# A change to a kernel

A Trainium2 kernel in raw Bass. Each change is traced through the code before it is run; then its result is given, and at the end why.

## The inputs

From the reference program:

~~~python
kernel_name = 'mk_gnn_resnorm_d1_gnn_r8_9aa351'
~~~

The reference program's inputs, by name, type and shape:

~~~text
x: float32 [4096, 512]
src: int32 [131072]
dst: int32 [131072]
edge_attr_8: float32 [131072, 8]
L0_gnn_Wq: float32 [512, 512]
L0_gnn_bq: float32 [512]
L0_gnn_Wk: float32 [512, 512]
L0_gnn_bk: float32 [512]
L0_gnn_Wv: float32 [512, 512]
L0_gnn_bv: float32 [512]
L0_gnn_Wo: float32 [512, 512]
L0_gnn_bo: float32 [512]
L0_gnn_ln1_g: float32 [512]
L0_gnn_ln1_b: float32 [512]
L0_gnn_ln2_g: float32 [512]
L0_gnn_ln2_b: float32 [512]
L0_gnn_W1: float32 [512, 1024]
L0_gnn_b1: float32 [1024]
L0_gnn_W2: float32 [1024, 512]
L0_gnn_b2: float32 [512]
~~~

## The kernel

This version passes the check below. Parts that the changes do not touch are left out, as marked.

~~~python
from contextlib import ExitStack
import concourse.bass as bass
from concourse import mybir
F32 = mybir.dt.float32
BF16 = mybir.dt.bfloat16
I32 = mybir.dt.int32
I16 = mybir.dt.int16
ALU = mybir.AluOpType
ACT = mybir.ActivationFunctionType
AX = mybir.AxisListType
P = 128
HEADS = 8
GROUP = 8
SUB = GROUP // 2
STREAMS = 8
SIDE = STREAMS // 2
REC = 12
LO = 64
# ... lines 19 to 27 left out
SEED = float(0x5F3759DF - (1 << 31))
WHOLE = 12582912.0
NO_COL = 1 << 20
def layer_kernel(nc, x, src, dst, edge_bias, Wq, bq, Wk, bk, Wv, bv, Wo, bo, ln1_g, ln1_b,
                 ln2_g, ln2_b, W1, b1, W2, b2, out):
    L, C = x.shape
# ... lines 34 to 36 left out
    NT = L // P
    KT = C // P
    HT = HID // P
    HI = L // LO
    COLS = E // P
    STEPS = COLS // STREAMS
    SPI = STEPS // NT
    TB = COLS // P
    RPP = L // P
    NAREA = (E // GROUP + 6 * L) // PEEL
    NBLK = NAREA * PEEL
    SH = SUB * HEADS
# ... lines 49 to 54 stand in the diff
    srcT = nc.dram_tensor("srcT", [COLS, P], I16, kind="Internal").ap()
    hiT = nc.dram_tensor("hiT", [COLS, P], I16, kind="Internal").ap()
# ... lines 57 to 63 stand in the diff
    x_rows = nc.dram_tensor("x_rows", [L, 2 * C], F32, kind="Internal").ap()
    kv = nc.dram_tensor("kv", [L, 2 * C], F32, kind="Internal").ap()
    blocks = records.rearrange("(n g) r -> n (g r)", g=GROUP)
    areas = records.rearrange("(n g) r -> n (g r)", g=FRONT)
    with ExitStack() as ctx:
        def sb(name, shape, dt=F32):
            return ctx.enter_context(nc.sbuf_tensor(name, shape, dt))
        def sem(name):
            return ctx.enter_context(nc.semaphore(name))
        HALF = GROUP * 2 * C
        region_a = sb("region_a", [P, RING * HALF])
        KV = [region_a[:, r * HALF:(r + 1) * HALF].rearrange("p (s c) -> p s c", s=GROUP) for r in range(RING)]
        pos_a = [0]
        def early(words):
            v = region_a[:, pos_a[0]:pos_a[0] + words]
            pos_a[0] += words
            return v
        edge_sb = early(COLS * HEADS)
        src_f, hi_f = (early(COLS) for _ in range(2))
        hi_b, lo_b = (early(COLS // 2).bitcast(BF16) for _ in range(2))
        int_a, int_b, dst_i = (early(COLS).bitcast(I32) for _ in range(3))
        x_in = early(C)
        srcb = [early(STREAMS * P // 2).bitcast(I16) for _ in range(2)]
# ... lines 87 to 93 stand in the diff
        Wqkv = region_b[:, 0:3 * KT * C].rearrange("p (w k n) -> p w k n", w=3, k=KT)
        keys_all = region_b[:, 3 * KT * C:3 * KT * C + L]
        Wo_sb = region_b[:, 0:KT * C].rearrange("p (k n) -> p k n", k=KT)
        W1_sb = region_b[:, KT * C:KT * C + KT * HID].rearrange("p (k n) -> p k n", k=KT)
        W2_sb = region_b[:, KT * C + KT * HID:].rearrange("p (k n) -> p k n", k=HT)
        REGION_C = 17536
        region_c = sb("region_c", [P, REGION_C])
        pos_c = [0]
        def part(words):
            v = region_c[:, pos_c[0]:pos_c[0] + words]
            pos_c[0] += words
            return v
        hitT = [part(SIDE * P) for _ in range(2)]
        sel = part(STREAMS * LO)
        eq = part(STREAMS * P // 2).bitcast(BF16)
        table_sb = part(SIDE * LO)
        greater = part(L // 2).bitcast(BF16)
        pad_rec = part(PADN * REC).rearrange("p (k r) -> p k r", k=PADN)
        hist_f = part(SIDE * LO)
        hist = part(STREAMS * LO)[0:HI, :].rearrange("h (s l) -> h s l", s=STREAMS)
        start_tab = part(STREAMS * LO)[0:HI, :].rearrange("h (s l) -> h s l", s=STREAMS)
        bias_bf = part(3 * C // 2).bitcast(BF16)[0:3, :]
        bias_c, bias_f, bias_r = (part(3 * KT).rearrange("p (w k) -> p w k", w=3) for _ in range(3))
        bias_cut = part(9 * KT // 2).bitcast(BF16).rearrange("p (i w k) -> p i w k", i=3, w=3)
        bo_all, b2_all, xb_row = part(C), part(C), part(2 * C)
        hi_oh = [part(STREAMS * HI // 2).bitcast(BF16).rearrange("p (l s) -> p l s", s=STREAMS) for _ in range(2)]
        lo_oh = [part(STREAMS * LO // 2).bitcast(BF16).rearrange("p (l s) -> p l s", s=STREAMS) for _ in range(2)]
        bins = part(STREAMS * LO // 2).bitcast(BF16).rearrange("p (l s) -> p l s", s=STREAMS)
        zeros_bf = part(STREAMS * LO // 2).bitcast(BF16)
        tri, triT, shifted = part(P), part(P), part(P)
        iota_i = part(P).bitcast(I32)
        deg, width, cum, blk, ones_lo, rid_f, key_w = (part(LO)[0:HI, :] for _ in range(7))
# ... lines 126 to 133 stand in the diff
        used_sort = pos_c[0]
        pos_c[0] = 0
        row_q = part(2 * C)
        rec_all = part(4 * FRONT * REC).rearrange("p (s r) -> p s r", r=REC)
        x_w = part(2 * C)
        acc, turned_in, turned_out = part(C), part(C), part(C)
        att, z2n = turned_in, turned_in
        attT, z2T = turned_out, turned_out
        s_w, z2, out_w = part(C), part(C), part(C)
        th, hT = part(HID // 2), part(HID)
        prods = part(GROUP * C).rearrange("p (s c) -> p s c", s=GROUP)
        vw = part(GROUP * C).rearrange("p (s c) -> p s c", s=GROUP)
        scT_sb, vT_sb = part(2 * P), part(C)
        assert max(used_sort, pos_c[0]) <= REGION_C
        pos_i = [sb(f"pos_i{i}", [P, STREAMS], I32) for i in range(2)]
        part_i = sb("part_i", [P, 1], I32)
        part_f = sb("part_f", [P, 1])
        side_i = sb("side_i", [P, 1], I32)
        side_f = sb("side_f", [P, 1])
        ones_bf = sb("ones_bf", [3, P], BF16)
        ident = sb("ident", [P, P])
        fold = sb("fold", [P, SH])
        quarter_f = sb("quarter_f", [P, 1])
        quarter_i = sb("quarter_i", [P, 1], I32)
        eps_t = sb("eps_t", [P, 1])
        offs = sb("offs", [HI, 1])
        ng_f = sb("ng_f", [NT, 1])
        ng_i = sb("ng_i", [NT, 1], I32)
# ... lines 162 to 172 left out
        row_all = sb("row_all", [P, NT, 4])
        row_w = sb("row_w", [P, 4])
        row_l = sb("row_l", [P, 4])
        row_x = sb("row_x", [P, 1], I32)
        page = sb("page", [P, 1])
        past = sb("past", [P, 1])
        area_i = sb("area_i", [P, 1], I32)
        cols = [sb(f"cols{r}", [P, GROUP], I32) for r in range(RING)]
        out_idx = sb("out_idx", [P, 1], I32)
        sc = sb("sc", [P, GROUP + 1, HEADS])
        pr = sb("pr", [P, GROUP + 2, HEADS])
        m_run = sb("m_run", [P, HEADS])
        l_run = sb("l_run", [P, HEADS])
        l_inv = sb("l_inv", [P, HEADS])
        singles = [ctx.enter_context(nc.psum_tensor(f"bank{i}", [P, 512], F32)) for i in range(4)]
        wide_ps = [ctx.enter_context(nc.psum_tensor(f"wide{b}", [P, 2, 512], F32)) for b in range(2)]
        bank = [singles[0], wide_ps[1][:, 0, :], singles[1], singles[2], singles[3], wide_ps[0][:, 0, :], wide_ps[0][:, 1, :], wide_ps[1][:, 1, :]]
# ... lines 190 to 195 stand in the diff
        wo_ps, y_ps = bank[3], bank[4]
        h_ps = bank[5:7]
        names = """kv00 kv01 kv02 kv03 kv10 kv11 kv12 kv13 kv20 kv21 kv22 kv23 more_loaded rec_loaded src_loaded edges_loaded weights_loaded consts_a pad_ready
# ... lines 199 to 205 stand in the diff
            att_sb wo_done z2_ready z2_turned z2_sb h_done0 h_done1 h_act0 h_act1 h_ready0 h_ready1 y_done y_taken out_ready out_sent consts_c
            s_ready quiet restarted pool_held dve_held sp_held""".split()
        S = {n: sem(n) for n in names}
        SRCB = [S["srcb0"], S["srcb1"]]
        SCAT = [S["scat0"], S["scat1"]]
        DMA_COUNTS = [S[f"kv{r}{pair}"] for r in range(RING) for pair in range(PAIRS)] + [S["more_loaded"]]
        H_ACT, H_READY = [S["h_act0"], S["h_act1"]], [S["h_ready0"], S["h_ready1"]]
        H_DONE = [S["h_done0"], S["h_done1"]]
        LANDED = [S[f"landed{pair}"] for pair in range(PAIRS)]
        V_READY = [S[f"v_pair{pair}"] for pair in range(PAIRS)]
        SUMMED = [S[f"summed{pair}"] for pair in range(PAIRS)]
# ... lines 217 to 219 left out
        def load_count(eng, t):
            return eng.value_load(n_groups[0:1, bass.ds(t, 1)], min_val=3, max_val=NBLK)
# ... lines 222 to 231 left out
        def _(sp):
# ... lines 233 to 243 left out
            for to, b in ((bo_all, bo), (b2_all, b2)):
                sp.dma_start(to, b.rearrange("(a n) -> a n", a=1).broadcast_to([P, C])).then_inc(S["weights_loaded"], 16)
# ... lines 246 to 255 left out
            sp.dma_start(row_info.rearrange("(h l) w -> h (l w)", h=HI),
                         info_w[:, :, :].rearrange("h l w -> h (l w)")).then_inc(S["info_out"], 16)
# ... lines 258 to 263 left out
            sp.dma_start(info_sb[:, :, :], row_info.rearrange("(p j) w -> p j w", p=P)).then_inc(S["keys_loaded"], 16)
            sp.dma_start(key_col[:, :], row_key.rearrange("(p j) -> p j", p=P)).then_inc(S["keys_loaded"], 16)
            sp.dma_start(keys_all, row_key.rearrange("(a n) -> a n", a=1).broadcast_to([P, L])).then_inc(S["keys_loaded"], 16)
# ... lines 267 to 271 left out
            def load_chunks(st, b):
                sp.wait_ge(S["srcb_used"], st + 1)
                sp.dma_start(srcb[b], chunk[bass.ds(st, 1), :].broadcast_to([P, STREAMS * P])).then_inc(SRCB[b], 16)
                for side in range(2):
                    of = slice(side * SIDE * P, (side + 1) * SIDE * P)
                    sp.dma_start(hib[b][side * HI:(side + 1) * HI, :], chunk_hi[bass.ds(st, 1), of].broadcast_to([HI, SIDE * P])).then_inc(SRCB[b], 16)
# ... lines 278 to 280 left out
            with tiles(sp) as it:
                sp.wait_ge(S["xb_ready"], it + 1)
                sp.dma_start(x_rows[bass.ts(it, P), :], xb_row).then_inc(S["x_out"], 16)
                for j in range(2, SPI):
                    load_chunks(it * SPI + j, j % 2)
                with sp.If(it < NT - 1):
                    nxt = nc.s_assert_within(it + 1, 1, NT - 1, skip_runtime_bounds_check_because="the If has it < NT - 1")
                    nxt = sp.snap(nxt)
                    sp.wait_ge(S["z1_ready"], it + 1)
                    sp.dma_start(x_in, x[bass.ts(nxt, P), :]).then_inc(S["x_loaded"], 16)
                    for b in range(2):
                        load_chunks(nxt * SPI + b, b)
                sp.wait_ge(S["qkv_sb"], it * 3 + 3)
# ... lines 294 to 303 stand in the diff
            sp.wait_ge(S["phase1_pe"], 1)
            sp.wait_ge(S["phase1_dve"], 1)
            sp.dma_start(Wo_sb, Wo.rearrange("(k p) n -> p k n", p=P)).then_inc(S["weights2"], 16)
            sp.dma_start(W1_sb, W1.rearrange("(k p) n -> p k n", p=P)).then_inc(S["weights2"], 16)
            sp.dma_start(W2_sb, W2.rearrange("(k p) n -> p k n", p=P)).then_inc(S["weights2"], 16)
            sp.wait_ge(S["ng_out"], 16)
            ring, since, need, n_resets = (sp.alloc_register(f"sp_{name}") for name in ("ring", "since", "need", "resets"))
            for r in (ring, since, need, n_resets):
                sp.reg_mov(r, 0)
            def arrived(r):
                if r == 0:
                    with sp.If(sp.snap(since) >= RESET_AT):
# ... lines 316 to 338 left out
        def _(pool):
# ... lines 340 to 344 left out
            pool.iota(rid_i[:, :], pattern=[[1, LO]], base=0, channel_multiplier=LO).then_inc(S["consts_a"], 1)
            pool.memset(pad_rec[:, :, 0:HEADS], PAD_BIAS).then_inc(S["pad_ready"], 1)
            pool.memset(pad_rec[:, :, HEADS:HEADS + 1].bitcast(I32), NO_COL).then_inc(S["pad_ready"], 1)
            pool.memset(pad_rec[:, :, HEADS + 1:REC], 0.0).then_inc(S["pad_ready"], 1)
            pool.memset(rec_w[0][:, :, HEADS + 1:REC], 0.0).then_inc(S["consts_c"], 1)
            pool.memset(rec_w[1][:, :, HEADS + 1:REC], 0.0).then_inc(S["consts_c"], 1)
            pool.memset(region_a[:, used_early:], 0.0).then_inc(S["consts_c"], 1)
            pool.wait_ge(S["consts_c"], 3)
            pool.wait_ge(S["table_cleared"], 16 * (NBLK * GROUP // (P * PADN)))
            with tiles(pool) as it:
                for j in range(SPI):
                    hold(S["pos_ready"], it * SPI + j + 1)
                    hold(S["rec_ready"], it * SPI + j + 1)
# ... lines 358 to 367 stand in the diff
            pool.wait_ge(S["x_out"], 16 * NT)
            pool.wait_ge(S["phase1_dve"], 1)
# ... lines 370 to 376 stand in the diff
            for r in (groups, ring, side, off, late, pages, since, n_resets, n_late, n_row, n_sent):
                pool.reg_mov(r, 0)
            pool.reg_mov(now, 1)
            def take_rows(to, of):
                pool.tensor_copy(to, of).then_inc(S["row_ready"], 1)
                pool.reg_add(n_row, n_row, 1)
                hold(S["row_ready"], pool.snap(n_row))
            def load_tile(u):
                pool.indirect_dma_start(rec_all[:, u * FRONT:(u + 1) * FRONT, :].rearrange("p s r -> p (s r)"), None, areas,
                                        bass.IndirectOffsetOnAxis(ap=row_w[:, 1:2].bitcast(I32), axis=0)).then_inc(S["rec_loaded"], 16)
                pool.indirect_dma_start(row_q[:, u * C:(u + 1) * C], None, q_rows,
                                        bass.IndirectOffsetOnAxis(ap=row_w[:, 0:1].bitcast(I32), axis=0)).then_inc(S["q_loaded"], 16)
            def load_x(u):
                take_rows(row_x[:, :], tile_row(u)[:, 0:1])
                pool.indirect_dma_start(x_w, None, x_rows, bass.IndirectOffsetOnAxis(ap=row_x[:, 0:1], axis=0)).then_inc(S["xb_loaded"], 16)
            def send():
                pool.indirect_dma_start(out, bass.IndirectOffsetOnAxis(ap=out_idx[:, 0:1], axis=0), out_w, None).then_inc(S["out_sent"], 16)
            def tile_row(u):
                return row_all[:, u, :].rearrange("p a w -> p (a w)").bitcast(I32)
            def late_page(t):
                take_rows(row_l[:, :].bitcast(I32), tile_row(bass.ds(t, 1)))
                with pool.If(pool.snap(pages) > 0):
                    pool.tensor_scalar(page[:, :], page[:, :], 1.0, None, ALU.add).then_inc(S["row_ready"], 1)
# ... lines 400 to 404 left out
                pool.tensor_scalar(past[:, :], row_l[:, 2:3], page[:, 0:1], float(NAREA - 1), ALU.is_le, ALU.mult).then_inc(S["row_ready"], 1)
                pool.reg_add(n_row, n_row, 1)
                hold(S["row_ready"], pool.snap(n_row))
                pool.tensor_scalar(area_i[:, :], row_l[:, 1:2].bitcast(I32), page[:, 0:1], past[:, 0:1], ALU.add, ALU.max).then_inc(S["row_ready"], 1)
# ... lines 409 to 411 left out
                def load(at):
                    pool.indirect_dma_start(rec_all[:, at * FRONT:(at + 1) * FRONT, :].rearrange("p s r -> p (s r)"), None, areas,
                                            bass.IndirectOffsetOnAxis(ap=area_i[:, 0:1], axis=0)).then_inc(S["more_loaded"], 16)
# ... lines 415 to 433 left out
            def gathers(r):
# ... lines 435 to 437 left out
                pool.tensor_copy(cols[r][:, :], rec_all[:, bass.ds(pool.snap(off, min_val=0, max_val=4 * FRONT - GROUP), GROUP), HEADS].bitcast(I32)
                                 ).then_inc(S["cols_ready"], 1)
                hold(S["cols_ready"], now)
                for s in range(GROUP):
                    if s and s % 2 == 0:
                        hold(V_READY[s // 2], now)
                    pool.indirect_dma_start(KV[r][:, s, :], None, kv, bass.IndirectOffsetOnAxis(ap=cols[r][:, s:s + 1], axis=0),
                                            bounds_check=L - 1, oob_is_err=False).then_inc(KVS[r][s // 2], 16)
                pool.reg_mov(ring, (r + 1) % RING)
            def between(t):
# ... lines 448 to 451 left out
                with pool.If(t > 0):
                    hold(S["s_ready"], t)
                    load_x(bass.ds(pool.snap(nc.s_assert_within(t - 1, 0, NT - 2, skip_runtime_bounds_check_because="the If has t > 0")), 1))
                with pool.If(t < NT - 1):
                    hold(S["q_loaded"], t * 16 + 16)
                    coming = pool.snap(nc.s_assert_within(t + 1, 1, NT - 1, skip_runtime_bounds_check_because="the If has t < NT - 1"))
                    take_rows(row_w[:, :].bitcast(I32), tile_row(bass.ds(coming, 1)))
                    with pool.If(pool.snap(side) > 0):
# ... lines 460 to 464 left out
            take_rows(row_w[:, :].bitcast(I32), tile_row(slice(0, 1)))
            load_tile(0)
            pool.reg_mov(count, load_count(pool, 0))
            with tiles(pool) as t:
                n = pool.snap(count, min_val=3, max_val=NBLK)
                pool.reg_mov(off, pool.snap(pool.snap(side) * FRONT))
# ... lines 471 to 489 left out
                pool.reg_mov(side, pool.snap(pool.snap(side) * -1 + 1))
# ... lines 491 to 499 left out
        def _(act):
            for i, to in enumerate((qx_row, kv_row)):
                for b0 in range(0, TB, 4):
                    w = min(4, TB - b0) * P
                    act.wait_ge(S["turned"], i * ((TB + 3) // 4) + b0 // 4 + 1)
                    last = act.copy(to.bitcast(I16)[:, b0 * P:b0 * P + w], bank[2 * i + b0 // 4][:, 0:w])
# ... lines 506 to 510 left out
            with tiles(act) as it:
                def table(j):
                    st = it * SPI + j
                    act.wait_ge(S["counted1"], st + 1)
                    act.wait_ge(S["g_done"], st)
                    act.copy(table_sb, count_ps).then_inc(S["table_ready"], 1)
                def fill(j):
                    st = it * SPI + j
                    act.wait_ge(SCAT[j % 2], (it * (SPI // 2) + j // 2) * 16 * STREAMS)
                    act.copy(rec_w[j % 2][:, :, 0:HEADS],
                             edge_sb[:, bass.ds(st * (STREAMS * HEADS), STREAMS * HEADS)].rearrange("p (s h) -> p s h", s=STREAMS)
                             )
                    act.copy(rec_w[j % 2][:, :, HEADS:HEADS + 1].rearrange("p s o -> p (s o)").bitcast(I32),
                             dst_i[:, bass.ds(st * STREAMS, STREAMS)]).then_inc(S["rec_ready"], 1)
                act.wait_ge(S["stats1"], it + 1)
# ... lines 526 to 528 left out
                act.wait_ge(S["z1_turned"], it + 1)
                for c in range(KT):
                    last = act.activation(zT1[:, c * P:(c + 1) * P], turn_ps[:, c * P:(c + 1) * P], ACT.Identity,
                                          bias=ln1_cols[:, 1, c:c + 1], scale=ln1_cols[:, 0, c:c + 1])
                last.then_inc(S["z1_sb"], 1)
                rows = (qx_row[:, 0:C], kv_row[:, 0:C], kv_row[:, C:2 * C])
                def keep(w):
                    act.wait_ge(S["qkv_done"], it * 3 + w + 1)
                    act.activation(rows[w], qkv_ps[w][:, :], ACT.Copy, scale=SCALE if w == 0 else 1.0).then_inc(S["qkv_sb"], 1)
                for j in range(1, SPI):
                    table(j)
                    fill(j)
                    if j == 2:
                        act.wait_ge(S["qkv_out"], it * 32)
# ... lines 543 to 546 left out
            act.mul(b1_half[:, :], b1_col[:, :], 0.5).then_inc(S["phase1_act"], 1)
            act.drain()
            act.preload_act_table(ACT.Exp)
            act.wait_ge(S["ng_out"], 16)
# ... lines 551 to 570 left out
            def weigh():
                v_part = region_a[:, bass.ds(act.snap(at, min_val=0, max_val=(RING - 1) * HALF), HALF)].rearrange("p (s c) -> p s c", s=GROUP)
# ... lines 573 to 580 left out
            def turn_att(k):
                act.wait_ge(S["att_turned"], k)
                act.copy(attT, turn_ps[:, :]).then_inc(S["att_sb"], 1)
            def turn_z2(k):
                act.wait_ge(S["z2_turned"], k + 1)
                for c in range(KT):
                    last = act.activation(z2T[:, c * P:(c + 1) * P], turn_ps[:, c * P:(c + 1) * P], ACT.Identity,
# ... lines 588 to 641 left out
        def _(dve):
# ... lines 643 to 646 left out
            dve.tensor_copy(iota_f[:, :], iota_i[:, :])
            dve.tensor_copy(part_f[:, :], part_i[:, :])
            dve.tensor_copy(rid_f[:, :], rid_i[:, :])
            dve.memset(zeros_bf[:, :], 0.0)
# ... lines 651 to 660 left out
            dve.tensor_scalar(shifted[:, :], iota_f[:, :], -float(HI), part_f[:, 0:1], ALU.add, ALU.is_equal)
            dve.tensor_scalar(fold[:, :], iota_f[:, 0:SH], quarter_f[:, 0:1], None, ALU.is_equal)
            dve.tensor_scalar(ident[:, :], iota_f[:, :], part_f[:, 0:1], None, ALU.is_equal)
            dve.tensor_scalar(tri[:, :], iota_f[:, :], part_f[:, 0:1], None, ALU.is_lt)
            dve.tensor_scalar(triT[:, :], iota_f[:, :], part_f[:, 0:1], None, ALU.is_gt)
            dve.wait_ge(S["src_loaded"], 16)
            dve.tensor_copy(src_f, int_a)
            dve.tensor_scalar(int_b, int_a, LO.bit_length() - 1, None, ALU.arith_shift_right)
# ... lines 669 to 672 left out
            dve.tensor_scalar(int_b, int_a, LO - 1, None, ALU.bitwise_and)
            dve.drain()
            dve.tensor_copy(lo_b, int_b)
            dve.tensor_copy(bins[:, :, :], iota_f[:, 0:LO].unsqueeze(2).broadcast_to([P, LO, STREAMS]))
            dve.drain()
            dve.drain().then_inc(S["keys_ready"], 1)
            def one_hots(b, c0):
                dve.tensor_tensor(hi_oh[b][:, :, :], hi_b[:, bass.ds(c0, STREAMS)].unsqueeze(1).broadcast_to([P, HI, STREAMS]),
                                  bins[:, 0:HI, :], ALU.is_equal)
                return dve.tensor_tensor(lo_oh[b][:, :, :], lo_b[:, bass.ds(c0, STREAMS)].unsqueeze(1).broadcast_to([P, LO, STREAMS]),
                                         bins[:, :, :], ALU.is_equal)
            with dve.Fori(0, STEPS // 2) as i:
# ... lines 685 to 692 left out
            dve.tensor_reduce(deg[:, :], hist[:, :, :].rearrange("h s l -> h l s"), AX.X, ALU.add)
            dve.drain()
            dve.tensor_scalar(deg_i[:, :], deg[:, :], float(GROUP - 1), None, ALU.add)
# ... lines 696 to 698 left out
            dve.tensor_scalar(width[:, :], nb_i[:, :], 1.0 / PEEL, (3.0 - PEEL) / PEEL, ALU.mult, ALU.add)
            dve.drain()
            dve.tensor_scalar(width[:, :], width[:, :], WHOLE, WHOLE, ALU.add, ALU.subtract)
            dve.drain()
            dve.tensor_scalar(width[:, :], width[:, :], 1.0, None, ALU.add)
            dve.drain()
            dve.tensor_tensor_scan(cum[:, :], ones_lo[:, :], width[:, :], 0.0, ALU.mult, ALU.add)
            dve.drain()
            dve.tensor_copy(offs[:, :], cum[:, LO - 1:LO]).then_inc(S["prefix_in"], 1)
            dve.tensor_tensor(blk[:, :], cum[:, :], width[:, :], ALU.subtract)
            dve.drain()
            dve.wait_ge(S["prefix_out"], 1)
            dve.tensor_scalar(blk[:, :], blk[:, :], turn_ps[0:HI, 0:1], None, ALU.add)
            dve.drain()
            dve.tensor_scalar(start_tab[:, 0, :], blk[:, :], float(FRONT), None, ALU.mult)
            dve.drain()
# ... lines 715 to 722 stand in the diff
            dve.drain()
            dve.tensor_tensor(key_w[:, :], key_w[:, :], rid_f[:, :], ALU.subtract)
            dve.drain().then_inc(S["info_ready"], 1)
            dve.wait_ge(S["weights_loaded"], 16 * 13)
            dve.tensor_copy(bias_cut[:, 0, :, :], bias_c)
            dve.drain()
            dve.tensor_copy(bias_f, bias_cut[:, 0, :, :])
            dve.drain()
            dve.tensor_tensor(bias_r, bias_c, bias_f, ALU.subtract)
            dve.drain()
            dve.tensor_copy(bias_cut[:, 1, :, :], bias_r)
# ... lines 734 to 736 left out
            dve.tensor_tensor(bias_r, bias_r, bias_f, ALU.subtract)
# ... lines 738 to 741 left out
            def hits(b, n):
                dve.wait_ge(SRCB[b], n * 48)
                dve.tensor_scalar(hitT[b], hib[b], side_f[:, 0:1], None, ALU.is_equal).then_inc(S["hit_ready"], 1)
            hits(0, 1)
            with tiles(dve) as it:
                def step(j):
                    st = it * SPI + j
                    b = j % 2
                    dve.wait_ge(S["counted1"], st)
                    one_hots(b, st * STREAMS).then_inc(S["oh1_ready"], 1)
                    dve.drain()
                    for s in range(STREAMS):
                        last = dve.scalar_tensor_tensor(eq[:, s * P:(s + 1) * P], srcb[b][:, s * P:(s + 1) * P],
                                                        src_f[:, bass.ds(st * STREAMS + s, 1)], tri[:, :],
                                                        ALU.is_equal, ALU.mult, accum_out=rank_w[:, s:s + 1])
                    last.then_inc(S["srcb_used"], 1)
                    if j < SPI - 1:
                        hits(1 - b, it * (SPI // 2) + (j + 1) // 2 + 1)
                    else:
                        with dve.If(it < NT - 1):
                            hits(0, (it + 1) * (SPI // 2) + 1)
                    dve.wait_ge(S["g_done"], st + 1)
                    dve.tensor_tensor(sel.rearrange("p (a s l) -> p a s l", a=2, s=SIDE),
                                      wide_ps[b][:, :, 0:SIDE * LO].rearrange("p a (s l) -> p a s l", s=SIDE),
                                      lo_oh[b][:, :, :].rearrange("p l (a s) -> p a s l", a=2), ALU.mult).then_inc(S["sel_free"], 1)
                    dve.drain()
                    dve.tensor_reduce(base_w[:, :], sel.rearrange("p (s l) -> p s l", s=STREAMS), AX.X, ALU.add)
                    dve.drain()
                    dve.wait_ge(SCAT[b], (it * (SPI // 2) + j // 2) * 16 * STREAMS)
                    dve.tensor_tensor(pos_i[b][:, :], base_w[:, :], rank_w[:, :], ALU.add).then_inc(S["pos_ready"], 1)
                dve.wait_ge(S["x_loaded"], it * 16 + 16)
                dve.bn_stats(stats[:, :], x_in)
                dve.drain()
                dve.bn_aggr(mv[:, 0:2], stats[:, :]).then_inc(S["stats1"], 1)
                dve.wait_ge(S["x_out"], it * 16)
                dve.tensor_tensor(xb_row[:, 0:C], x_in, bo_all, ALU.add)
                dve.tensor_tensor(xb_row[:, C:2 * C], x_in, b2_all, ALU.add).then_inc(S["xb_ready"], 1)
                step(0)
                dve.wait_ge(S["std1"], it + 1)
                dve.reciprocal(rstd[:, 0:1], std[:, :])
                dve.drain()
# ... lines 783 to 799 stand in the diff
                "groups", "now", "at", "was", "off", "front", "page_left", "late", "count", "q_at", "older", "oldest", "sent", "bias_at"))
            for r in (groups, at, was, off, front, late, q_at, older, oldest, sent):
                dve.reg_mov(r, 0)
            dve.reg_mov(now, 1)
            for sem_of in ("v_pair2", "v_pair3"):
                dve.sem_inc(S[sem_of], RING)
            dve.sem_inc(S["s_ready"], 1)
            dve.sem_inc(S["acc_taken"], 1)
            def slots(reg):
                return region_a[:, bass.ds(dve.snap(reg, min_val=0, max_val=(RING - 1) * HALF), HALF)].rearrange("p (s c) -> p s c", s=GROUP)
            def heads(ap):
                return ap.rearrange("p (h d) -> p h d", h=HEADS)
            def products():
                q = row_q[:, bass.ds(dve.snap(q_at, min_val=0, max_val=C), C)]
                kv_in = slots(at)
                dve.wait_ge(S["scT_ready"], groups)
                for pair in range(PAIRS):
                    of = slice(2 * pair, 2 * pair + 2)
                    dve.wait_ge(LANDED[pair], now)
                    last = dve.tensor_tensor(prods[:, of, :], kv_in[:, of, 0:C],
                                             q.unsqueeze(1).broadcast_to([P, 2, C]), ALU.mult)
                    if pair % 2:
                        last.then_inc(PRODS[pair // 2], 1)
            def weigh():
                kv_in = slots(was)
                dve.wait_ge(S["p_ready"], groups)
                for s in range(SUB, GROUP, 2):
                    dve.wait_ge(SUMMED[s // 2], groups)
                    dve.tensor_tensor(vw[:, s:s + 2, :].rearrange("p s (h d) -> p s h d", h=HEADS),
                                      kv_in[:, s:s + 2, C:2 * C].rearrange("p s (h d) -> p s h d", h=HEADS),
                                      pr[:, s + 1:s + 3, :].unsqueeze(3).broadcast_to([P, 2, HEADS, D]),
                                      ALU.mult).then_inc(V_READY[s // 2], 1)
            def add_sum():
                dve.wait_ge(S["acc_ready"], groups)
                dve.tensor_tensor(acc, acc, acc_ps[:, :], ALU.add).then_inc(S["acc_taken"], 1)
                dve.drain()
            def scale(of):
                return dve.tensor_tensor(heads(acc), heads(of), pr[:, 0, :].unsqueeze(2).broadcast_to([P, HEADS, D]), ALU.mult)
            def add_weights():
                dve.tensor_tensor(pr[:, GROUP + 1, :], l_run[:, :], pr[:, 0, :], ALU.mult)
                dve.drain()
                dve.tensor_reduce(l_run[:, :], pr[:, 1:GROUP + 2, :].rearrange("p s h -> p h s"), AX.X, ALU.add)
            def first_weights():
                dve.tensor_reduce(l_run[:, :], pr[:, 1:GROUP + 1, :].rearrange("p s h -> p h s"), AX.X, ALU.add)
            def finish(k):
# ... lines 845 to 850 left out
                dve.tensor_tensor(heads(att), heads(acc), l_inv[:, :].unsqueeze(2).broadcast_to([P, HEADS, D]), ALU.mult).then_inc(S["att_ready"], 1)
            def softmax(bias):
                dve.wait_ge(S["sc_summed"], groups)
                dve.tensor_tensor(sc[:, 1:GROUP + 1, :], sc_ps.rearrange("p (s h) -> p s h", s=GROUP), bias, ALU.add)
                dve.drain()
                dve.tensor_reduce(m_run[:, :], sc[:, :, :].rearrange("p s h -> p h s"), AX.X, ALU.max)
                dve.drain()
                dve.tensor_tensor(sc[:, :, :], sc[:, :, :], m_run[:, :].unsqueeze(1).broadcast_to([P, GROUP + 1, HEADS]),
                                  ALU.subtract).then_inc(S["sc_ready"], 1)
                dve.drain()
            def silu(k, a):
                of = slice(a * HID // 2, (a + 1) * HID // 2)
                dve.wait_ge(H_ACT[a], k)
                dve.scalar_tensor_tensor(hT[:, of], th, 1.0, hT[:, of], ALU.add, ALU.mult).then_inc(H_READY[a], 1)
            def last_stats(k):
                dve.wait_ge(S["y_done"], k + 1)
                dve.tensor_tensor(s_w, s_w, y_ps[:, :], ALU.add).then_inc(S["y_taken"], 1)
# ... lines 868 to 872 left out
            def inverse_root(of):
                dve.tensor_scalar(var_w[:, :], mv[:, 2 * of + 1:2 * of + 2], EPS, None, ALU.add)
                dve.drain()
                dve.tensor_scalar(root[:, :].bitcast(I32), var_w[:, :].bitcast(I32), -0.5, SEED, ALU.mult, ALU.add)
                for three in (3.0, 12.0, 768.0):
                    dve.drain()
                    dve.scalar_tensor_tensor(root_t[:, :], root[:, :], var_w[:, 0:1], root[:, :], ALU.mult, ALU.mult)
                    dve.drain()
                    dve.scalar_tensor_tensor(root[:, :], root_t[:, :], -three, root[:, :], ALU.add, ALU.mult)
                dve.drain()
                dve.tensor_scalar(rstd[:, of:of + 1], root[:, :], 2.0 ** -13, None, ALU.mult)
                dve.drain()
            def middle(k):
                dve.wait_ge(S["xb_loaded"], k * 16)
                dve.wait_ge(S["wo_done"], k)
                dve.tensor_tensor(z2, wo_ps[:, :], x_w[:, 0:C], ALU.add)
# ... lines 889 to 894 left out
                dve.tensor_scalar(z2n, z2, mv[:, 0:1], rstd[:, 0:1], ALU.subtract, ALU.mult).then_inc(S["z2_ready"], 1)
            def last_norm(u):
                inverse_root(1)
                dve.tensor_copy(out_idx[:, :], row_all[:, u, 0].bitcast(I32))
                dve.tensor_scalar(out_w, s_w, mv[:, 2:3], rstd[:, 1:2], ALU.subtract, ALU.mult)
                dve.drain().then_inc(S["out_ready"], 1)
            def residual():
                dve.tensor_tensor(s_w, z2, x_w[:, C:2 * C], ALU.add).then_inc(S["s_ready"], 1)
                dve.drain()
            def finished(t):
                with dve.If(t > 2):
# ... lines 906 to 910 left out
                    last_norm(bass.ds(dve.snap(nc.s_assert_within(t - 3, 0, NT - 4, skip_runtime_bounds_check_because="the If has t > 2")), 1))
# ... lines 912 to 914 left out
            def body(t, stage):
# ... lines 916 to 953 left out
                if stage < 3:
                    page_in = rec_all[:, bass.ds(dve.snap(front, min_val=0, max_val=FRONT), FRONT), 0:HEADS]
                    softmax(page_in[:, stage * GROUP:(stage + 1) * GROUP, :])
                else:
# ... lines 958 to 964 left out
                    softmax(rec_all[:, bass.ds(dve.snap(bias_at, min_val=0, max_val=4 * FRONT - GROUP), GROUP), 0:HEADS])
# ... lines 966 to 1004 left out
        def _(pe):
            pe.wait_ge(S["keys_ready"], 1)
            for i, of in enumerate((src_f, hi_f)):
                for b in range(TB):
                    last = pe.transpose(bank[2 * i + b // 4][:, (b % 4) * P:(b % 4 + 1) * P], of[:, b * P:(b + 1) * P], ident[:, :])
# ... lines 1010 to 1012 left out
            pe.matmul(count_ps, zeros_bf[:, 0:P], zeros_bf[:, 0:SIDE * LO], start=True, stop=True)
            pe.sem_inc(S["onehots_free"], 2)
            pe.sem_inc(S["srcb_used"], 2)
            def count(b):
                for s in range(SIDE):
                    for side in range(2):
                        last = pe.matmul(count_ps[side * HI:(side + 1) * HI, s * LO:(s + 1) * LO], hi_oh[b][:, :, side * SIDE + s],
                                         lo_oh[b][:, :, side * SIDE + s], start=False, stop=True, skip_group_check=True)
                return last
            with pe.Fori(0, STEPS // 2) as i:
                for b in range(2):
                    pe.wait_ge(S["onehots_ready"], i * 2 + b + 1)
                    count(b).then_inc(S["onehots_free"], 1)
            pe.wait_ge(S["onehots_free"], STEPS + 2)
            pe.sem_inc(S["hist_done"], 1)
            pe.wait_ge(S["hist_in"], 1)
            for side in range(2):
                last = pe.matmul(hist_ps[:, side * SIDE * LO:(side + 1) * SIDE * LO], ident[:, side * HI:(side + 1) * HI], hist_f,
                                 start=True, stop=True)
            last.then_inc(S["hist_turned"], 1)
# ... lines 1033 to 1046 stand in the diff
                    pe.wait_ge(S["hit_ready"], st + 1)
                    pe.wait_ge(S["table_ready"], st + 1)
                    pe.wait_ge(S["sel_free"], st)
                    for s in range(SIDE):
                        for side in range(2):
                            rows = slice(side * HI, (side + 1) * HI)
                            last = pe.matmul(wide_ps[b][:, side, s * LO:(s + 1) * LO], hitT[b][rows, s * P:(s + 1) * P],
# ... lines 1054 to 1059 stand in the diff
                    pe.matmul(qkv_ps[w][:, :], ones_bf[:, :], bias_bf[:, w * C:(w + 1) * C], start=True, stop=False)
                    for c in range(KT):
                        last = pe.matmul(qkv_ps[w][:, :], zT1[:, c * P:(c + 1) * P], Wqkv[:, w, c, :],
                                         start=False, stop=c == KT - 1)
                    last.then_inc(S["qkv_done"], 1)
                step(0)
                pe.wait_ge(S["z1_ready"], it + 1)
                for c in range(KT):
                    last = pe.transpose(turn_ps[:, c * P:(c + 1) * P], z1[:, c * P:(c + 1) * P], ident[:, :])
                last.then_inc(S["z1_turned"], 1)
                for j in range(1, SPI):
                    step(j)
                    if j == 1:
                        pe.wait_ge(S["z1_sb"], it + 1)
# ... lines 1074 to 1079 stand in the diff
            pe.wait_ge(S["sel_free"], STEPS + 1)
            pe.wait_ge(S["ng_out"], 16)
            groups, now, ahead, count, older = (pe.alloc_register(f"pe_{n}") for n in ("groups", "now", "ahead", "count", "older"))
            pe.reg_mov(older, 0)
            pe.reg_mov(groups, 0)
            pe.reg_mov(now, 1)
            pe.reg_mov(ahead, RING)
            for sem_of in ("y_taken", "y_done", "z2_turned", "acc_ready", "summed0", "summed1", "summed2", "summed3"):
                pe.sem_inc(S[sem_of], 1)
            prod_cols = prods.rearrange("p s (h j i) -> p i (s h) j", h=HEADS, j=FOLD)
            def sum_d(a):
# ... lines 1091 to 1094 left out
                for i in range(D // FOLD):
                    last = pe.matmul(scT_ps[:, a * P:(a + 1) * P], prod_cols[:, i, a * SH:(a + 1) * SH], ident[:, :],
# ... lines 1097 to 1104 left out
            def sum_v(pair):
# ... lines 1106 to 1108 left out
                for s in (2 * pair, 2 * pair + 1):
                    for c in range(KT):
                        last = pe.matmul(vT_ps[:, c * P:(c + 1) * P], vw[:, s, c * P:(c + 1) * P], ident[:, :],
                                         start=s == 0 and c == 0, stop=s == GROUP - 1, is_transpose=True,
                                         skip_group_check=True)
                last.then_inc(SUMMED[pair], 1)
            def turn_sum():
                pe.wait_ge(S["vT_sb_ready"], now)
                pe.wait_ge(S["acc_taken"], groups)
                for c in range(KT):
                    last = pe.transpose(acc_ps[:, c * P:(c + 1) * P], vT_sb[:, c * P:(c + 1) * P], ident[:, :])
                last.then_inc(S["acc_ready"], 1)
            def turn_att(k):
                pe.wait_ge(S["att_ready"], k)
                for c in range(KT):
                    last = pe.transpose(turn_ps[:, c * P:(c + 1) * P], att[:, c * P:(c + 1) * P], ident[:, :])
# ... lines 1125 to 1131 left out
            def turn_z2(k):
                pe.wait_ge(S["z2_ready"], k)
                for c in range(KT):
                    last = pe.transpose(turn_ps[:, c * P:(c + 1) * P], z2n[:, c * P:(c + 1) * P], ident[:, :])
# ... lines 1136 to 1219 left out
def kernel(**inputs):
# ... lines 1221 to 1226 left out
    for name in _INS:
        a = _np.ascontiguousarray(inputs[name])
        arrays[f"in_{name}_dram"] = a
        args.append(nc.dram_tensor(f"in_{name}_dram", a.shape, _mybir.dt.from_np(a.dtype), kind="ExternalInput").ap())
    shape = inputs["x"].shape
    args.append(nc.dram_tensor("out_0_dram", shape, _mybir.dt.float32, kind="ExternalOutput").ap())
# ... lines 1233 to 1235 left out
~~~

## The check

Each version is built for the chip and then run in the instruction-level simulator with its race detector on. The run must end, and the outputs must be finite and agree with the reference within bounds. A version can fail by a data race, a semaphore race, a deadlock, NaN or inf, wrong values, a read of memory that it has not written, or a refusal by the build. The simulator fills memory that was never written with NaN and refuses most reads of bytes that still belong to an earlier tile.

## Change 1, to the kernel above

~~~diff
--- before.py
+++ after.py
@@ -49,6 +49,7 @@
     FOLD = P // SH
     PADN = 80
     SCALE = float(D) ** -0.5
+    assert RPP == NT and NT * 4 <= P
     assert HT == 8 and FOLD == 4 and D % FOLD == 0 and NT > 1
     assert L < 1 << 15 and 2 * HI == P
     assert SPI % 2 == 0 and SPI * NT == STEPS and (NBLK * GROUP) % (P * PADN) == 0 and NT % 2 == 0
@@ -57,7 +58,6 @@
     records = nc.dram_tensor("records", [NBLK * GROUP, REC], F32, kind="Internal").ap()
     row_info = nc.dram_tensor("row_info", [L, 4], F32, kind="Internal").ap()
     row_key = nc.dram_tensor("row_key", [L], F32, kind="Internal").ap()
-    rows_ranked = nc.dram_tensor("rows_ranked", [L, 4], F32, kind="Internal").ap()
     bias_rows = nc.dram_tensor("bias_rows", [3, 3 * C], BF16, kind="Internal").ap()
     n_groups = nc.dram_tensor("n_groups", [1, NT + 1], I32, kind="Internal").ap()
     q_rows = nc.dram_tensor("q_rows", [L, C], F32, kind="Internal").ap()
@@ -87,7 +87,6 @@
         hib = [early(SIDE * P // 2).bitcast(I16) for _ in range(2)]
         qx_row, kv_row = early(2 * C), early(2 * C)
         z1, zT1 = early(C), early(C)
-        ranked_sb = early(P * 4)[0:NT, :].rearrange("t (p w) -> t p w", w=4)
         used_early = pos_a[0]
         assert used_early <= RING * HALF
         region_b = sb("region_b", [P, KT * C + KT * HID + HT * C])
@@ -126,8 +125,10 @@
         deg_i, nb_i, rid_i = (part(LO)[0:HI, :].bitcast(I32) for _ in range(3))
         info_w = part(4 * LO)[0:HI, :].rearrange("h (l w) -> h l w", w=4)
         iota_f = part(P)
-        key_col, rank_f = part(RPP), part(RPP)
-        rank_i = part(RPP).bitcast(I32)
+        key_col = part(RPP)
+        rank_f, rank_t, rank_p = part(1), part(1), part(1)
+        place_oh, tile_info = part(P), part(NT * 4).rearrange("p (t w) -> p t w", w=4)
+        widest = part(NT)
         info_sb = part(RPP * 4).rearrange("p (j w) -> p j w", w=4)
         rec_w = [part(STREAMS * REC).rearrange("p (s r) -> p s r", s=STREAMS) for _ in range(2)]
         rank_w, base_w = part(STREAMS), part(STREAMS)
@@ -190,6 +191,7 @@
         hist_ps = bank[3][0:HI, :]
         count_ps = bank[0][:, 0:SIDE * LO]
         turn_ps = bank[2]
+        rows_ps = bank[0][:, SIDE * LO:SIDE * LO + NT * 4]
         qkv_ps = [bank[3], bank[4], bank[3]]
         scT_ps, sc_ps = bank[0][:, 0:2 * P], bank[0][:, 2 * P:2 * P + 2 * SH]
         vT_ps, acc_ps = bank[1], bank[7]
@@ -199,7 +201,7 @@
             table_cleared bias_cut bias_out bias_in hist_in hist_turned keys_ready turned turned_sb turned_out onehots_free onehots_ready hist_done prefix_in
             prefix_out info_ready info_out keys_loaded srcb0 srcb1 srcb_used hit_ready g_done sel_free oh1_ready
             counted1 table_ready pos_ready rec_ready scat0 scat1 x_loaded stats1 std1 z1_ready z1_turned z1_sb x_out
-            qkv_done qkv_sb qkv_out rank_ready ranked ranked_loaded ng_ready ng_out phase1_dve phase1_act
+            qkv_done qkv_sb qkv_out place_ready placed rows_ready ng_turned ng_ready ng_out phase1_dve phase1_act
             phase1_pe weights2 q_loaded xb_ready xb_loaded cols_ready row_ready prods_a prods_b scT_ready
             scT_sb_ready sc_summed sc_ready p_ready v_pair0 v_pair1 v_pair2 v_pair3 summed0 summed1 summed2 summed3 landed0 landed1 landed2 landed3 vT_sb_ready acc_ready acc_taken
             att_ready att_turned
@@ -294,10 +296,6 @@
                 sp.sem_inc(S["sp_held"], 1)
                 sp.dma_start(q_rows[bass.ts(it, P), :], qx_row[:, 0:C]).then_inc(S["qkv_out"], 16)
                 sp.dma_start(kv[bass.ts(it, P), :], kv_row).then_inc(S["qkv_out"], 16)
-            sp.wait_ge(S["ranked"], 16 * RPP)
-            sp.wait_ge(S["z1_turned"], NT)
-            sp.dma_start(ranked_sb, rows_ranked.rearrange("(t p) w -> t p w", p=P)).then_inc(S["ranked_loaded"], 16)
-            sp.dma_start(row_all[:, :, :], rows_ranked.rearrange("(t p) w -> p t w", p=P)).then_inc(S["ranked_loaded"], 16)
             with nc.allow_non_contiguous_dma(reason="one word a tile"):
                 sp.wait_ge(S["ng_ready"], 1)
                 sp.dma_start(n_groups[0:1, 0:NT].rearrange("a t -> t a"), ng_i[:, :]).then_inc(S["ng_out"], 16)
@@ -358,10 +356,6 @@
                     for s in range(STREAMS):
                         pool.indirect_dma_start(records, bass.IndirectOffsetOnAxis(ap=pos_i[j % 2][:, s:s + 1], axis=0),
                                                 rec_w[j % 2][:, s, :], None).then_inc(SCAT[j % 2], 16)
-            pool.wait_ge(S["rank_ready"], 1)
-            for j in range(RPP):
-                pool.indirect_dma_start(rows_ranked, bass.IndirectOffsetOnAxis(ap=rank_i[:, j:j + 1], axis=0),
-                                        info_sb[:, j, :], None).then_inc(S["ranked"], 16)
             for h in range(2):
                 pool.wait_ge(SCAT[h], 16 * STREAMS * STEPS // 2)
             pool.wait_ge(S["qkv_out"], 32 * NT)
@@ -370,7 +364,7 @@
             pool.wait_ge(S["phase1_act"], 1)
             pool.wait_ge(S["ng_out"], 16)
             pool.wait_ge(S["phase1_pe"], 1)
-            pool.wait_ge(S["ranked_loaded"], 32)
+            pool.wait_ge(S["rows_ready"], 1)
             names = "groups now ring side off page_left late pages since n_resets n_late n_row n_sent count".split()
             groups, now, ring, side, off, page_left, late, pages, since, n_resets, n_late, n_row, n_sent, count = (
                 pool.alloc_register(f"pool_{name}") for name in names)
@@ -715,8 +709,8 @@
             for s in range(1, STREAMS):
                 dve.tensor_tensor(start_tab[:, s, :], start_tab[:, s - 1, :], hist[:, s - 1, :], ALU.add)
                 dve.drain()
-            dve.tensor_copy(info_w[:, :, 0].bitcast(I32), rid_i[:, :])
-            dve.tensor_copy(info_w[:, :, 1].bitcast(I32), blk[:, :])
+            dve.tensor_copy(info_w[:, :, 0], rid_f[:, :])
+            dve.tensor_copy(info_w[:, :, 1], blk[:, :])
             dve.tensor_copy(info_w[:, :, 2], width[:, :])
             dve.tensor_copy(info_w[:, :, 3], nb_i[:, :])
             dve.tensor_scalar(key_w[:, :], nb_i[:, :], 2047.0, float(L), ALU.min, ALU.mult)
@@ -783,17 +777,31 @@
                 dve.wait_ge(S["z1_turned"], it)
                 dve.tensor_scalar(z1, x_in, mv[:, 0:1], rstd[:, 0:1], ALU.subtract, ALU.mult).then_inc(S["z1_ready"], 1)
                 step(1)
-                dve.tensor_scalar(greater, keys_all, key_col[:, bass.ds(it, 1)], 0.0, ALU.is_gt, ALU.add,
-                                  accum_out=rank_f[:, bass.ds(it, 1)])
+                dve.tensor_scalar(greater, keys_all, key_col[:, bass.ds(it, 1)], 0.0, ALU.is_gt, ALU.add, accum_out=rank_f)
+                dve.drain()
+                dve.tensor_scalar(rank_t, rank_f, 1.0 / P, 0.5 / P - 0.5, ALU.mult, ALU.add)
+                dve.drain()
+                dve.tensor_scalar(rank_t, rank_t, WHOLE, WHOLE, ALU.add, ALU.subtract)
+                dve.drain()
+                dve.scalar_tensor_tensor(rank_p, rank_t, -float(P), rank_f, ALU.mult, ALU.add)
+                dve.drain()
+                dve.wait_ge(S["placed"], it)
+                dve.tensor_scalar(place_oh, iota_f[:, :], rank_p, None, ALU.is_equal)
+                dve.scalar_tensor_tensor(tile_info[:, :, :], iota_f[:, 0:NT].unsqueeze(2).broadcast_to([P, NT, 4]), rank_t,
+                                         info_sb[:, bass.ds(it, 1), :].broadcast_to([P, NT, 4]), ALU.is_equal, ALU.mult).then_inc(S["place_ready"], 1)
                 for j in range(2, SPI):
                     step(j)
-            dve.drain()
-            dve.tensor_copy(rank_i[:, :], rank_f[:, :]).then_inc(S["rank_ready"], 1)
+            dve.wait_ge(S["placed"], NT)
+            rows_in = rows_ps.rearrange("p (t w) -> p t w", w=4)
+            dve.tensor_copy(widest, rows_in[:, :, 3])
+            dve.tensor_copy(row_all[:, :, 0:2].bitcast(I32), rows_in[:, :, 0:2])
+            dve.tensor_copy(row_all[:, :, 2:4], rows_in[:, :, 2:4])
+            dve.drain().then_inc(S["rows_ready"], 1)
+            dve.wait_ge(S["ng_turned"], 1)
+            dve.tensor_reduce(ng_f[:, :], turn_ps[0:NT, 0:P], AX.X, ALU.max)
+            dve.drain()
+            dve.tensor_scalar(ng_i[:, :], ng_f[:, :], 3.0, None, ALU.max).then_inc(S["ng_ready"], 1)
             dve.drain().then_inc(S["phase1_dve"], 1)
-            dve.wait_ge(S["ranked_loaded"], 32)
-            dve.tensor_reduce(ng_f[:, :], ranked_sb[:, :, 3], AX.X, ALU.max)
-            dve.drain()
-            dve.tensor_scalar(ng_i[:, :], ng_f[:, :], 3.0, None, ALU.max).then_inc(S["ng_ready"], 1)
             dve.wait_ge(S["ng_out"], 16)
             dve.wait_ge(S["qkv_out"], 32 * NT)
             groups, now, at, was, off, front, page_left, late, count, q_at, older, oldest, sent, bias_at = (dve.alloc_register(f"dve_{n}") for n in (
@@ -1033,14 +1041,19 @@
             pe.wait_ge(S["prefix_in"], 1)
             pe.matmul(turn_ps[0:HI, 0:1], triT[0:HI, 0:HI], offs[:, :], start=True, stop=True).then_inc(S["prefix_out"], 1)
             pe.wait_ge(S["info_ready"], 1)
+            pe.matmul(bank[0][:, 0:SIDE * LO + NT * 4], zeros_bf[:, 0:P], zeros_bf[:, 0:SIDE * LO + NT * 4], start=True, stop=True)
             for side, of in enumerate((ident, shifted)):
                 last = pe.matmul(count_ps, of[0:HI, :], start_tab[:, side * SIDE:(side + 1) * SIDE, :].rearrange("h s l -> h (s l)"),
-                                 start=side == 0, stop=side == 1)
+                                 start=False, stop=True, skip_group_check=True)
             last.then_inc(S["counted1"], 1)
             pe.wait_ge(S["weights_loaded"], 16 * 13)
             pe.wait_ge(S["bias_in"], 16)
             pe.sem_inc(S["sel_free"], 1)
             with tiles(pe) as it:
+                def place():
+                    pe.wait_ge(S["place_ready"], it + 1)
+                    pe.matmul(rows_ps, place_oh, tile_info[:, :, :].rearrange("p t w -> p (t w)"), start=False, stop=True,
+                              skip_group_check=True).then_inc(S["placed"], 1)
                 def step(j):
                     st = it * SPI + j
                     b = j % 2
@@ -1054,6 +1067,8 @@
                                              table_sb[rows, s * LO:(s + 1) * LO], start=True, stop=True)
                     last.then_inc(S["g_done"], 1)
                     pe.wait_ge(S["oh1_ready"], st + 1)
+                    if j == 2:
+                        place()
                     count(b).then_inc(S["counted1"], 1)
                 def project(w):
                     pe.wait_ge(S["qkv_sb"], it * 3 + w // 2)
@@ -1074,6 +1089,9 @@
                     project(j - 1)
                 for w in range(SPI - 1, 3):
                     project(w)
+            pe.wait_ge(S["rows_ready"], 1)
+            pe.wait_ge(S["z1_sb"], NT)
+            pe.transpose(turn_ps[0:NT, 0:P], widest, ident[:, :]).then_inc(S["ng_turned"], 1)
             pe.wait_ge(S["qkv_done"], 3 * NT)
             pe.sem_inc(S["phase1_pe"], 1)
             pe.wait_ge(S["qkv_sb"], 3 * NT)
~~~

### Trace

1. Hunks in order.
- New assert: `RPP == NT and NT * 4 <= P`.
- DRAM `rows_ranked` and SBUF `ranked_sb` are removed.
- Region C drops `rank_i` and the wide `rank_f`. It gains one-word `rank_f`, `rank_t`, `rank_p`, plus `place_oh`, `tile_info`, `widest`.
- `rows_ps` is bank[0] from column SIDE*LO, NT*4 wide.
- Semaphores: `rank_ready ranked ranked_loaded` go; `place_ready placed rows_ready ng_turned` come.
- SP loses two loads and two waits. Pool loses the rank scatters and now waits on `rows_ready`.
- `info_w` columns 0 and 1 become fp32.
- DVE computes tile and place per iteration, reads `rows_ps` after the loop, and reduces a transposed `widest` into `ng_f`.
- PE zeroes 384 columns, seeds counts with start=False, runs `place()` at j == 2, and transposes `widest`.

2. Sizes. `2 * HI == P` gives HI=64, L=4096, NT=RPP=32, so the assert holds: 32*4=128. `HT == 8` gives HID=1024. Region B holds `3*KT*C + L` words beside `KT*C + KT*HID + HT*C`; C=512 fits exactly (10240 each). Does `if j == 2` ever run? SPI must be even. `(NBLK*GROUP) % (P*PADN) == 0` needs a multiple of 10240. E=131072 (SPI=4) gives about 40960*8=327680, which divides; E=65536 (SPI=2) gives about 262144, which does not. The `project(j - 1)` layout also suits SPI=4, so `place()` runs once per iteration.

3. Region C space. The change is -64 +3+128+128+32 = +227 words. The sum of the phase-1 parts: 12406 through `info_w`, 12534 with `iota_f`, 12857 with `widest`, 13193 with `base_w`. This is well under 17536. The part offsets after the three one-word parts are odd but fp32, which needs only 4-byte alignment.

4. Rank arithmetic. For rank = 128t+p, the first op gives t + p/128 + 1/256 - 1/2, from t-0.496 to t+0.496. Adding WHOLE = 1.5*2^23 rounds to an integer, giving t. `rank_p` = rank - 128t = p. At rank 0: 0, 0. At rank 127: 0.496 rounds to 0, place 127. At 4095: 31, 127. A drain stands after each dependent write, including before the pointer-scalar reads. Keys stay at most about 2047*4096, below 2^24, and differ by row id, so ranks are distinct.

5. Placement. `place_oh[q, m] = (m == rank_p[q])`, and `tile_info[q, t, w] = (t == rank_t[q]) * info_sb[q, it, w]`. The matmul gives each (place, tile) exactly one nonzero term over 32 iterations. `info_sb` and `key_col` both view rows as `(p j)`, so column `it` matches. Is `info_sb` loaded before DVE reads it? It shares `keys_loaded` with `key_col` and `keys_all`, three increments of 16. DVE's own wait is in left-out lines. The keys DMAs are not ordered among themselves, so a wait protecting the last two must take the full 48, and that covers `info_sb`.

6. Accumulation bits. The Trainium skill's PSUM page says `first_mm` clears a whole bank on the written quadrants, then a later non-first matmul adds where bits are set. `pe.matmul(bank[0][:, 0:384], ..., start=True)` writes zeros and sets the bits for columns 0 to 383. `zeros_bf` has 512 bf16 columns, so 0:384 is inside. Start-table matmuls, counts and `place()` all use start=False, and no later phase-1 matmul into bank 0 has start=True: `wide_ps` are banks 1, 5, 6, 7, qkv uses 3 and 4, turns use 2. Count values and rows therefore both survive.

7. Handshake. it=0: DVE waits `placed` >= 0, writes, `place_ready`=1, then step(2) raises `oh1_ready`. PE in step(2) raises g_done 3, waits `oh1_ready` 3 and `place_ready` 1, and raises `placed` to 1. it=1: DVE waits `placed` >= 1 before overwriting. it=31: PE waits 32 and `placed` reaches 32. No cycle appears, because DVE raises `place_ready` before the step(2) one-hots that PE already needs. `place_oh` has no increment of its own, but the later `tile_info` instruction on the same strict-FIFO engine carries it, as in `one_hots`.

8. Bank 0 sharing inside the loop. ACT reads `count_ps` in `table(j)` after `counted1 >= st+1`. For st=3 that needs count(2), issued after `place()`. The read for st=2 ended before `table_ready`, which PE awaited. PE and ACT do not meet in the bank.

9. Bank 0 at the loop's end. DVE reads `rows_ps` after `placed` >= 32, satisfied in step(2) of it=31. PE still has count for st=127 writing columns 0:256 of the same bank. DVE has awaited g_done 128, which precedes that count; nothing printed makes DVE await `counted1` 129. Can they meet? The bytes are disjoint (columns 0:256 against 256:384), so no value is at stake. For overlap in time, between g_done 128 and the read DVE runs a 512-element product from PSUM, a drain, a 512-element reduce at 1x, a drain and the `pos_i` add, above 1 µs. PE's eight matmuls of 64 bf16 columns follow g_done and `oh1_ready`, both met once DVE passes its g_done wait, roughly 0.5 µs. The gap holds by timing rather than by semaphore. The page's rule is to guard by bank and quadrant, so this stays open as a risk.

10. Final reads. `row_all[:, :, 0:2].bitcast(I32)` receives fp32 integers converted to int32, and columns 2:4 stay fp32, the format `out_idx`, `row_w` and `row_l` expect. `info_w` columns 0 and 1 now carry `rid_f` and `blk` as fp32, both whole numbers and written before. One PSUM input per copy is legal, and the outputs are in SBUF.

11. Group counts. The `widest` transpose [128, 32] lands in `turn_ps[0:32, 0:128]`. Previous use of bank 2 is closed by `z1_sb` >= NT, which means ACT has read it. DVE waits `ng_turned`, reduces 128 columns to [32, 1], drains, and raises `ng_ready`. `rows_ready` comes from a drain, so `widest` is complete.

12. `pe.sem_inc(S["phase1_pe"], 1)` follows the transpose and does not wait for it. Could Pool overwrite `widest` early? Pool also waits `phase1_dve`, now raised after DVE awaited `ng_turned`, and `ng_out`; DVE and ACT wait `ng_out`. Closed.

13. Deadlock check of the tail. PE waits `rows_ready`, which needs only `placed` 32 and DVE step(3). DVE waits `ng_turned`, which needs `rows_ready` and ACT's `z1_sb` 32. SP waits `ng_ready`, then `phase1_pe` and `phase1_dve`. No ring. The removed Pool and SP waits served removed buffers, except that Pool's `ranked_loaded` wait also covered `row_all`, which `rows_ready` now does.

14. Weighing. Values, bits, space and ordering close. The riskiest new access is the DVE read of `rows_ps` beside the last `count(b)` in bank 0. It is disjoint in bytes and separated by more DVE work than the count takes, while `dve.wait_ge(S["placed"], NT)` closes the data dependence itself. The forecast is a pass, with a bank conflict as the main alternative.

Verdict before the run: it passes the check (chance of passing: 70 in 100).

### Result

The version failed with a data race.

~~~text
PsumBankConflict: PSUM bank conflict (core 0): DVE READ(bank0) and the earlier PE WRITE(bank0) both use PSUM bank 0, partitions 0-31, and nothing orders them: the earlier instruction is PE instruction #3729 and engine DVE is only synchronized with PE instructions through #3722.
Prior Instruction I-3273 :  PE Matmult out=[dt.float32@bank0_set+192:[[512, 64], [1, 64]]] in=[dt.bfloat16@region_c_set+20463:[[35072, 128], [8, 64]], dt.bfloat16@region_c_set+19439:[[35072, 128], [8, 64]]] start_tensor_calc=False stop_tensor_calc=True tile_size=(128, 64) tile_position=(0, 0) 
Current Instruction I-2314 : DVE TensorCopy wait:S[placed]>=32 out=[dt.float32@region_c_set+12825:[[17536, 128], [1, 32]]] in=[dt.float32@bank0_set+259:[[512, 128], [4, 32]]] 
~~~

## Trying a fix

Step 9 found this: the PE write at `bank0_set+192` is a matmul of `count_ps`, and the DVE read at offset 259 is the `widest` copy. `S[placed]>=32` leaves the last `count(b)` open. DVE needs `counted1` at STEPS + 1, which that count raises.

~~~diff
--- before.py
+++ after.py
@@ -793,4 +793,5 @@
                     step(j)
             dve.wait_ge(S["placed"], NT)
+            dve.wait_ge(S["counted1"], STEPS + 1)
             rows_in = rows_ps.rearrange("p (t w) -> p t w", w=4)
             dve.tensor_copy(widest, rows_in[:, :, 3])
~~~

`counted1` gets one increment from the start table and one from each of STEPS counts, so STEPS + 1 closes every phase-1 write of bank 0 before the three copies. The last count needs only one-hots that DVE has already made, so no ring forms. PE's later bank 0 work follows `rows_ready`. The main risk is a second fault hidden behind this one, in the tail or in the converted values. Chance of passing: 86 in 100.

The patched version passed the check.

The run confirms that the wait for STEPS + 1 on `counted1` orders the read after the last `count(b)`, and that no second fault was hidden; the patched version was not run on a chip. The patch cures the fault and keeps every part of the change. It gives up only the overlap of the three copies of `rows_in` with that last count. The printed lines show no other place to mend.

## Why change 1 failed

The deciding rule is in the Trainium skill's PSUM page: two engines on one bank and quadrant need an order, even at disjoint columns. Before the change no such order was needed here, because the ranked rows went through `rows_ranked` and DVE reduced `ranked_sb` in SBUF, with no DVE read of bank 0 between the loop and the second phase, where DVE reads `sc_ps`.

On a chip an overlap would raise `PSUM_COLLISION` and can return wrong read data. Whether these two would meet in time is not run; the DVE work in between makes it uncertain.

The trace in hindsight. Step 9 found the exact pair, noting that "nothing printed makes DVE await `counted1` 129". It then weighed durations: "The gap holds by timing rather than by semaphore." That let an estimated gap stand in for an order. The check fails accesses that nothing orders, and the page's rule that the same step recalls asks for a guard by bank and quadrant. Its remark that with disjoint bytes "no value is at stake" is false for a chip: the page reports colliding readers getting wrong data at disjoint columns.

Step 14 then wrote that "ordering" closes, against step 9's own open finding, and offered `dve.wait_ge(S["placed"], NT)`, which does not cover the last `count(b)`, issued after `place()`. DVE's `counted1` wait at st = 127 reaches only 127, two short of what the patched version waits for.

The region C sum in step 3 agrees with the message: `widest` starts at 12825 and ends at 12857.

To carry over. When a new result shares a PSUM bank with an older accumulation, check that every access of another engine to that bank and quadrant, read or write, is ordered before or after the new read, not only the matmul that made its own columns. An estimate of durations does not close a missing order.
